# A change to a kernel

A Trainium2 kernel in Tile. Each change is traced through the code before it is run; then its result is given, and at the end why.

## The kernel

This version passes the check below. Parts that the changes do not touch are left out, as marked.

~~~python
import math
from contextlib import ExitStack
import concourse.bass as bass
import concourse.tile as tile
from concourse import mybir
from concourse.bass import ds
from concourse._compat import with_exitstack
F32 = mybir.dt.float32
F32R = mybir.dt.float32r
BF16 = mybir.dt.bfloat16
I32 = mybir.dt.int32
AF = mybir.ActivationFunctionType
OP = mybir.AluOpType
AX = mybir.AxisListType
PSUM = bass.MemoryType.PSUM
DRAM = bass.MemoryType.DRAM
EXP_LN = "natural_log_exp_and_others"
P = 128
NB = 125
H = 8
HD = 32
EPS = 1e-5
CLIP = 10.0
DEN_LO = 1e-25
DEN_HI = 1e30
EMAX = 75.0
def col(ap1d):
    return ap1d.rearrange("(p o) -> p o", o=1)
@with_exitstack
def tile_gnn(ctx: ExitStack, tc: tile.TileContext, x, src, dst,
# ... lines 31 to 33 left out
    N, C = x.shape
    E = src.shape[0]
    FF = W1.shape[0]
    NW = N // NB
    EB = E // NB
    SL = CAP * P
    NS = NW * CAP
    NHI = -(-N // P)
    H3 = 3 * NHI
    KC = C // P
    FC = FF // P
    TW = C + 2
    SW = 2 * C + 2
    QS = 1.0 / math.sqrt(HD)
    SCLIP = CLIP * math.sqrt(HD)
    assert NW * NB == N and EB * NB == E and KC == 2 and CAP % 2 == 0 and SL <= E
    const = ctx.enter_context(tc.tile_pool(name="const", bufs=1))
    dram = ctx.enter_context(tc.tile_pool(name="dram", bufs=1, space=DRAM))
    ctx.enter_context(tc.manual_schedule())
    kv_d = dram.tile([N, 2 * C], F32, name="kv_d")
    drow_d = dram.tile([NW, SL], BF16, name="drow_d")
    lrow_d = dram.tile([NW, SL], BF16, name="lrow_d")
    tab_d = dram.tile([N, SW], F32, name="tab_d")
    t_d = dram.tile([N, 2 * TW], F32, name="t_d")
    xe_d = dram.tile([NW, P, CAP, C], F32, name="xe_d")
    ident = const.tile([P, P], F32, name="ident")
    jp = const.tile([P, P], I32, name="jp")
    nc.gpsimd.iota(jp, pattern=[[1, P]], base=0, channel_multiplier=-1)
    nc.vector.tensor_scalar(ident, jp, 0.0, None, op0=OP.is_equal)
    iota_f = const.tile([P, P], F32, name="iota_f")
    nc.gpsimd.iota(iota_f, pattern=[[1, P]], base=0, channel_multiplier=0,
                   allow_small_or_imprecise_dtypes=True)
    iota_b = const.tile([P, P], BF16, name="iota_b")
    nc.vector.tensor_copy(iota_b, iota_f)
    iota_p = const.tile([P, 1], F32, name="iota_p")
    nc.gpsimd.iota(iota_p, pattern=[[0, 1]], base=0, channel_multiplier=1,
                   allow_small_or_imprecise_dtypes=True)
    wbase = const.tile([P, NW], F32, name="wbase")
    nc.gpsimd.iota(wbase, pattern=[[NB, NW]], base=0, channel_multiplier=0,
                   allow_small_or_imprecise_dtypes=True)
    ones_c = const.tile([P, 1], F32, name="ones_c")
    nc.vector.memset(ones_c, 1.0)
    ones_r = const.tile([1, P], F32, name="ones_r")
    nc.vector.memset(ones_r, 1.0)
    eps_c = const.tile([P, 1], F32, name="eps_c")
    nc.vector.memset(eps_c, EPS)
    c15 = const.tile([P, 1], F32, name="c15")
    nc.vector.memset(c15, 1.5)
    identb = const.tile([P, P], BF16, name="identb")
    nc.vector.tensor_copy(identb, ident)
    WkvT = const.tile([P, KC, 2 * C], F32, name="WkvT")
    WqT = const.tile([P, KC, C], F32, name="WqT")
    WpT = const.tile([P, KC, C], F32, name="WpT")
    W1T = const.tile([P, KC, FF], F32, name="W1T")
    W2T = const.tile([P, FC, C], F32, name="W2T")
    WsT = const.tile([P, KC, C], F32, name="WsT")
    WtT = const.tile([P, KC, TW], F32, name="WtT")
    WfcT = const.tile([P, KC, C], F32, name="WfcT")
    brow = const.tile([1, 4, C], F32, name="brow")
    b1p = const.tile([P, FC], F32, name="b1p")
    wat = const.tile([P, C], F32, name="wat")
    srcI = const.tile([P, NS], I32, name="srcI")
    rel = const.tile([P, NS], F32, name="rel")
    inw = const.tile([P, NS], F32, name="inw")
    flags = const.tile([1, 4], F32, name="flags")
    nc.vector.memset(flags, 0.0)
    def transpose_weight(wn, rows, dst_of, ps_pool, pool):
        R = rows // P
        cols = wn.shape[2]
        for k in range(cols // P):
            for r0 in range(0, R, 4):
                n = min(4, R - r0)
                ps = ps_pool.tile([P, 4, P], F32, name="wtp", bufs=2)
                for r in range(n):
                    nc.tensor.transpose(ps[:, r, :], wn[:, r0 + r, k * P:(k + 1) * P], ident)
                nc.scalar.activation(dst_of(k, r0 * P, n * P),
                                     ps[:, :n, :].rearrange("p r c -> p (r c)"), AF.Copy)
    with tc.tile_pool(name="su", bufs=2) as su, tc.tile_pool(name="sups", bufs=2, space=PSUM) as sups:
        def load_w(W, name):
            rows, cols = W.shape
            t = su.tile([P, rows // P, cols], F32, name=name, bufs=1)
            nc.sync.dma_start(t, W.rearrange("(r p) c -> p r c", p=P))
            return t
        dstI = su.tile([NB, EB], I32, name="dstI", bufs=1)
        nc.sync.dma_start(dstI, dst.rearrange("(p e) -> p e", p=NB))
        wk_n = load_w(Wk, "wk_n")
        wv_n = load_w(Wv, "wv_n")
        xin = su.tile([NB, NW, C], F32, name="xin", bufs=1)
        xv = x.rearrange("(w p) c -> p w c", p=NB)
        w0 = 0
        while w0 < NW:
            w1 = min(NW, w0 + 5)
            nc.sync.dma_start(xin[:, w0:w1, :], xv[:, w0:w1, :])
            w0 = w1
        bkv = su.tile([NB, 2, C], F32, name="bkv", bufs=1)
        nc.scalar.dma_start(bkv[:, 0, :], bk.partition_broadcast(NB))
        nc.scalar.dma_start(bkv[:, 1, :], bv.partition_broadcast(NB))
        for i, b in enumerate((bq, bp, b2, b_fc)):
            nc.scalar.dma_start(brow[:, i, :], b.rearrange("(o c) -> o c", o=1))
        nc.scalar.dma_start(wat, W_attn[0].partition_broadcast(P))
        transpose_weight(wk_n, C, lambda k, l, n: WkvT[:, k, l:l + n], sups, su)
        transpose_weight(wv_n, C, lambda k, l, n: WkvT[:, k, C + l:C + l + n], sups, su)
        dstF = su.tile([NB, EB], F32, name="dstF", bufs=1)
        nc.vector.tensor_copy(dstF, dstI)
        cnt = su.tile([NB, NW], F32, name="cnt", bufs=1)
        nc.vector.memset(cnt, 0.0)
        scr = su.tile([NB, EB], F32, name="scr", bufs=1)
        for w in range(1, NW):
            nc.vector.tensor_scalar(scr, dstF, float(NB * w), 0.0, op0=OP.is_lt, op1=OP.add,
                                    accum_out=cnt[:, w:w + 1])
        pso = sups.tile([1, NW], F32, name="misc", bufs=1)
        nc.tensor.matmul(pso, ones_c[:NB], cnt, start=True, stop=True)
        offI = su.tile([1, NW], I32, name="offI", bufs=1)
        nc.vector.tensor_scalar(offI, pso, float(E - SL), None, op0=OP.min)
        WG = 5
        for g0 in range(0, NW, WG):
            g1 = min(NW, g0 + WG)
            n = g1 - g0
            si = su.tile([CAP, WG, P], I32, name="si")
            di = su.tile([CAP, WG, P], I32, name="di")
# ... lines 154 to 157 left out
            sf = su.tile([CAP, WG, P], F32, name="sf")
            df = su.tile([CAP, WG, P], F32, name="df")
# ... lines 160 to 163 left out
            db = su.tile([CAP, WG, P], BF16, name="db")
            nc.vector.tensor_copy(db[:, :n], df[:, :n])
            nc.sync.dma_start(drow_d[g0:g1].rearrange("w (j p) -> j w p", p=P), db[:, :n])
            lI = su.tile([CAP, WG, P], I32, name="lI")
            nc.vector.tensor_scalar(lI[:, :n], si[:, :n], P - 1, None, op0=OP.bitwise_and)
            lb = su.tile([CAP, WG, P], BF16, name="lb")
            nc.vector.tensor_copy(lb[:, :n], lI[:, :n])
            nc.sync.dma_start(lrow_d[g0:g1].rearrange("w (j p) -> j w p", p=P), lb[:, :n])
            ps = sups.tile([P, 2, WG * CAP], F32, name="idxp", bufs=1)
# ... lines 173 to 178 left out
        for w in range(NW):
            if w % 2 == 0:
                m = min(2, NW - w)
                psx = sups.tile([P, 2, KC, NB], F32, name="psx")
                for i in range(m):
# ... lines 184 to 186 left out
                xT = su.tile([P, 2, KC, NB], F32, name="xT")
                nc.scalar.activation(xT[:, :m], psx[:, :m], AF.Copy)
            ps = sups.tile([NB, 2 * C], F32, name="pskv")
            for k in range(KC):
                nc.tensor.matmul(ps, xT[:, w % 2, k, :], WkvT[:, k, :], start=(k == 0), stop=(k == KC - 1))
            kvt = su.tile([NB, 2 * C], F32, name="kvt", bufs=3)
            nc.vector.tensor_tensor(kvt, ps, bkv.rearrange("p a c -> p (a c)"), op=OP.add)
            nc.scalar.dma_start(kv_p[:, w, :], kvt)
        nc.vector.tensor_scalar(inw, rel, 0.0, float(NB - 1), op0=OP.max, op1=OP.min)
        nc.vector.tensor_tensor(inw, inw, rel, op=OP.is_equal)
        cov = su.tile([P, 1], F32, name="cov", bufs=1)
        nc.vector.tensor_reduce(cov, inw, AX.X, OP.add)
        psc = sups.tile([1, 1], F32, name="misc", bufs=1)
        nc.tensor.matmul(psc, ones_c, cov, start=True, stop=True)
        nc.vector.tensor_scalar(flags[:, 0:1], psc, float(E), None, op0=OP.not_equal)
        wn = load_w(Wq, "wq_n")
        transpose_weight(wn, C, lambda k, l, n: WqT[:, k, l:l + n], sups, su)
        wn = load_w(Wp, "wp_n")
        transpose_weight(wn, C, lambda k, l, n: WpT[:, k, l:l + n], sups, su)
        wn = load_w(W1, "w1_n")
        transpose_weight(wn, FF, lambda k, l, n: W1T[:, k, l:l + n], sups, su)
        wn = su.tile([P, KC, FF], F32, name="w2_n", bufs=1)
# ... lines 209 to 214 left out
        wn = load_w(W_fc, "wf_n")
        transpose_weight(wn, C, lambda k, l, n: WfcT[:, k, l:l + n], sups, su)
        cols = su.tile([P, KC, 3], F32, name="cols", bufs=1)
        nc.scalar.dma_start(cols[:, :, 0], ln_g.rearrange("(k p) -> p k", p=P))
        nc.scalar.dma_start(cols[:, :, 1], ln_b.rearrange("(k p) -> p k", p=P))
        nc.scalar.dma_start(cols[:, :, 2], W_attn[0].rearrange("(k p) -> p k", p=P))
        b1c = su.tile([P, FC], F32, name="b1c", bufs=1)
        nc.scalar.dma_start(b1c, b1.rearrange("(f p) -> p f", p=P))
        psb = sups.tile([P, FC], F32, name="misc", bufs=1)
        for f in range(FC):
            for k in range(KC):
                nc.tensor.matmul(psb[:, f:f + 1], W1T[:, k, f * P:(f + 1) * P], cols[:, k, 1:2],
                                 start=(k == 0), stop=(k == KC - 1))
        nc.vector.tensor_tensor(b1p, psb, b1c, op=OP.add)
        for k in range(KC):
            nc.vector.tensor_scalar(W1T[:, k, :], W1T[:, k, :], cols[:, k, 0:1], None, op0=OP.mult)
        psu = sups.tile([P, KC], F32, name="misc", bufs=1)
        for k in range(KC):
# ... lines 233 to 235 left out
        nc.vector.memset(WtT[:, :, C:], 0.0)
        nc.vector.tensor_scalar(WtT[:, :, C], psu, 0.2, None, op0=OP.mult)
    def copy_act(o, i):
        nc.scalar.activation(o, i, AF.Copy)
    def layer_norm(pool, xin_, o):
        st = pool.tile([NB, 6], F32, name="lst")
        nc.vector.bn_stats(st, xin_)
        mv = pool.tile([NB, 2], F32, name="lmv")
        nc.vector.bn_aggr(mv, st)
        yield
        r = pool.tile([NB, 6], F32, name="lrr")
# ... lines 247 to 254 left out
        yield
        nc.vector.tensor_scalar(o, xin_, mv[:, 0:1], r[:, 5:6], op0=OP.subtract, op1=OP.mult)
        yield
    def transpose_rows(pool, pp, xin_, name):
        ps = pp.tile([P, KC, NB], F32, name="np", bufs=2)
        for k in range(KC):
            nc.tensor.transpose(ps[:, k, :], xin_[:, k * P:(k + 1) * P], ident[:NB, :NB])
        t = pool.tile([P, KC, NB], F32, name=name)
        copy_act(t, ps)
        return t
    def make_q(pool, pp, xw):
        xT = transpose_rows(pool, pp, xw, "qxT")
        yield None
        ps = pp.tile([NB, C], F32, name="np", bufs=2)
        for k in range(KC):
            nc.tensor.matmul(ps, xT[:, k, :], WqT[:, k, :], start=(k == 0), stop=False)
        nc.tensor.matmul(ps, ones_r[:, :NB], brow[:, 0, :], start=False, stop=True)
        q2 = pool.tile([NB, 2, C], F32, name="q2")
        nc.scalar.activation(q2[:, 0, :].bitcast(F32R), ps, AF.Copy)
        nc.vector.tensor_tensor(q2[:, 1, :].bitcast(F32R), ps, q2[:, 0, :], op=OP.subtract)
        yield q2
    def expand(ps, ohT, q2):
        nc.tensor.matmul(ps, ohT.bitcast(F32R), q2[:, 0, :].bitcast(F32R), start=True, stop=False)
        nc.tensor.matmul(ps, ohT.bitcast(F32R), q2[:, 1, :].bitcast(F32R), start=False, stop=True)
    def node_phase(pool, pp, acc, xw, tab_dst, t_dst):
        rd = pool.tile([NB, H], F32, name="rd")
        nc.vector.tensor_scalar(rd, acc[:, C:], 1e-6, None, op0=OP.max)
        nc.vector.reciprocal(rd, rd)
        wvn = pool.tile([NB, C], F32, name="wvn")
        nc.vector.tensor_tensor(wvn.rearrange("p (h d) -> p h d", h=H),
                                acc[:, :C].rearrange("p (h d) -> p h d", h=H),
                                rd[:, :, None].to_broadcast([NB, H, HD]), op=OP.mult)
        yield
        wT = transpose_rows(pool, pp, wvn, "nT")
        yield
        ps = pp.tile([NB, C], F32, name="np", bufs=2)
        for k in range(KC):
            nc.tensor.matmul(ps, wT[:, k, :], WpT[:, k, :], start=(k == 0), stop=False)
        nc.tensor.matmul(ps, ones_r[:, :NB], brow[:, 1, :], start=False, stop=True)
        xr = pool.tile([NB, C], F32, name="xr")
        nc.vector.tensor_tensor(xr, ps, xw, op=OP.add)
        yield
        xh = pool.tile([NB, C], F32, name="xh")
        yield from layer_norm(pool, xr, xh)
        nc.vector.tensor_tensor(xr, xr, xw, op=OP.add)
        hT = transpose_rows(pool, pp, xh, "nT")
        yield
        g = pool.tile([P, FC, NB], F32, name="gel")
        pss = []
        for f0 in range(0, FC, 4):
            ps = pp.tile([P, 4, P], F32, name="np", bufs=2)
# ... lines 306 to 313 left out
            nc.scalar.activation(g[:, f, :], pss[f // 4][:, f % 4, :NB], AF.Gelu, bias=b1p[:, f:f + 1])
        nc.scalar.preload_act_table_set(EXP_LN)
        yield
        ps = pp.tile([NB, C], F32, name="np", bufs=2)
        nc.tensor.matmul(ps, ones_r[:, :NB], brow[:, 2, :], start=True, stop=False)
        for f in range(FC):
            nc.tensor.matmul(ps, g[:, f, :], W2T[:, f, :], start=False, stop=(f == FC - 1))
            if f % 2:
                yield
        nc.vector.tensor_tensor(xr, ps, xr, op=OP.add)
        row = pool.tile([NB, SW], F32, name="row")
        yield from layer_norm(pool, xr, row[:, TW:])
        x1T = transpose_rows(pool, pp, row[:, TW:], "nT")
        yield
        pss = pp.tile([NB, C], F32, name="np", bufs=2)
# ... lines 329 to 331 left out
        pst = pp.tile([NB, TW], F32, name="np", bufs=2)
# ... lines 333 to 335 left out
        th = pool.tile([NB, 2, TW], F32, name="th")
        nc.scalar.activation(th[:, 0, :].bitcast(F32R), pst, AF.Copy)
        yield
        nc.vector.tensor_tensor(pss, pst[:, :C], row[:, :C], op=OP.add)
        nc.vector.tensor_tensor(th[:, 1, :].bitcast(F32R), pst, th[:, 0, :], op=OP.subtract)
        sl = pool.tile([NB, 1], F32, name="sl")
        nc.vector.scalar_tensor_tensor(wvn, pss, 0.0, wat[:NB], op0=OP.max, op1=OP.mult, accum_out=sl)
        nc.vector.scalar_tensor_tensor(row[:, C:C + 1], sl, -0.8, pst[:, C:C + 1],
                                       op0=OP.mult, op1=OP.subtract)
        nc.vector.memset(row[:, C + 1:C + 2], 0.0)
        nc.sync.dma_start(tab_dst, row)
        nc.sync.dma_start(t_dst, th.rearrange("p a c -> p (a c)"))
        yield
    def final_phase(pool, pp, agg, x1, out_dst):
        ag = pool.tile([NB, C], F32, name="ag")
        copy_act(ag, agg)
        yield
        aT = transpose_rows(pool, pp, ag, "aT")
        yield
        ps = pp.tile([NB, C], F32, name="np", bufs=2)
        for k in range(KC):
            nc.tensor.matmul(ps, aT[:, k, :], WfcT[:, k, :], start=(k == 0), stop=False)
        nc.tensor.matmul(ps, ones_r[:, :NB], brow[:, 3, :], start=False, stop=True)
        y = pool.tile([NB, C], F32, name="y")
        nc.vector.tensor_tensor(y, ps, x1, op=OP.add)
        o = pool.tile([NB, C], F32, name="o")
        yield from layer_norm(pool, y, o)
        nc.sync.dma_start(out_dst, o)
        yield
    def run_all(gen):
        r = None
        for v in gen:
            r = v
        return r
    def gather(o, table, idx):
        nc.gpsimd.indirect_dma_start(out=o, out_offset=None, in_=table,
                                     in_offset=bass.IndirectOffsetOnAxis(ap=idx, axis=0))
# ... lines 373 to 376 left out
    PR = CAP // 2
    class Background:
        def __init__(self):
            self.gens = []
        def add(self, gen):
            self.gens.append(gen)
            return gen
        def tick(self):
            if self.gens and next(self.gens[0], self) is self:
                self.gens.pop(0)
        def finish(self, gen):
            while gen in self.gens:
                self.tick()
        def drain(self):
            while self.gens:
                self.tick()
    GB = 4
    GROUPS = [(w, b, min(GB, CAP - b)) for w in range(NW) for b in range(0, CAP, GB)]
    GPW = -(-CAP // GB)
    def target_onehot(pool, w, o):
        rb = pool.tile([NB, SL], BF16, name="rb", bufs=1)
        nc.sync.dma_start(rb, drow_d[w].partition_broadcast(NB))
        yield
        nc.vector.tensor_scalar(o, rb, iota_p[:NB], None, op0=OP.is_equal)
        yield
    def fast_l0():
        with tc.tile_pool(name="l0", bufs=2) as pool, \
                tc.tile_pool(name="l0n", bufs=2) as npool, \
                tc.tile_pool(name="l0p", bufs=2, space=PSUM) as pp:
            Q, DT, XW, KVP, WVT, OT, OH, ACC, SC, ST = {}, {}, {}, {}, {}, {}, {}, {}, {}, {}
            NG = len(GROUPS)
            bg = Background()
            def prologue(w):
                XW[w] = npool.tile([NB, C], F32, name="xw", bufs=3)
                nc.sync.dma_start(XW[w], x_w[w])
                DT[w] = pool.tile([NB, SL], BF16, name="dt")
                yield from target_onehot(pool, w, DT[w])
                for v in make_q(npool, pp, XW[w]):
                    Q[w] = v
                    yield
            def issue_gather(i):
                w, b0, n = GROUPS[i]
                KVP[i] = pool.tile([P, GB, 2 * C], F32, name="kvp", bufs=4)
                for a in range(n):
                    c = w * CAP + b0 + a
                    gather(KVP[i][:, a, :], kv_d[:, :], srcI[:, c:c + 1])
            def onehot_t(i):
                w, b0, n = GROUPS[i]
                OT[i] = pool.tile([NB, GB * P], F32, name="ot", bufs=3)
                nc.scalar.activation(OT[i][:, :n * P].bitcast(F32R), DT[w][:, b0 * P:(b0 + n) * P], AF.Copy)
            def score_mm(i):
                w, b0, n = GROUPS[i]
                SC[i] = pp.tile([P, GB, C], F32, name="qe")
                for a in range(n):
                    expand(SC[i][:, a, :], OT[i][:, a * P:(a + 1) * P], Q[w])
            def onehot(i):
                w, b0, n = GROUPS[i]
                ps = pp.tile([P, GB, P], BF16, name="tp", bufs=1)
                for a in range(n):
                    nc.tensor.transpose(ps[:, a, :NB], DT[w][:, (b0 + a) * P:(b0 + a + 1) * P], identb[:NB, :NB])
                OH[i] = pool.tile([P, GB, P], F32, name="oh", bufs=4)
                copy_act(OH[i][:, :n, :NB], ps[:, :n, :NB])
            def products(i):
                n = GROUPS[i][2]
                ST[i] = pool.tile([P, GB, C], F32, name="pr")
                nc.vector.tensor_tensor(ST[i][:, :n], SC[i][:, :n], KVP[i][:, :n, :C], op=OP.mult)
            def head_sums(i):
                n = GROUPS[i][2]
                s = pool.tile([P, GB, H], F32, name="s", bufs=3)
                nc.vector.tensor_reduce(s[:, :n], ST[i][:, :n].rearrange("p a (h d) -> p a h d", h=H), AX.X, OP.add)
                ST[i] = s
            def exps(i):
                n = GROUPS[i][2]
                s = ST[i]
                nc.vector.tensor_scalar(s[:, :n], s[:, :n], SCLIP, -SCLIP, op0=OP.min, op1=OP.max)
                WVT[i] = pool.tile([P, GB, C + H], F32, name="wv", bufs=3)
                nc.scalar.activation(WVT[i][:, :n, C:], s[:, :n], AF.Exp, scale=QS)
            def weigh(i):
                n = GROUPS[i][2]
                wv = WVT[i]
                nc.vector.tensor_tensor(
                    wv[:, :n, :C].rearrange("p a (h d) -> p a h d", h=H),
                    KVP[i][:, :n, C:].rearrange("p a (h d) -> p a h d", h=H),
                    wv[:, :n, C:, None].to_broadcast([P, n, H, HD]), op=OP.mult)
            def segsum(i, lo, hi):
                w, b0, n = GROUPS[i]
                if b0 == 0 and lo == 0:
                    ACC[w] = pp.tile([NB, C + H], F32, name="acc", bufs=1)
                for a in range(lo, min(hi, n)):
                    nc.tensor.matmul(ACC[w], OH[i][:, a, :NB], WVT[i][:, a, :],
                                     start=(b0 + a == 0), stop=(b0 + a == CAP - 1))
                if lo < n <= hi and b0 + n == CAP:
                    g = node_phase(npool, pp, ACC[w], XW[w], tab_w[w], t_w[w])
                    next(g)
                    bg.add(g)
            nc.scalar.preload_act_table_set(EXP_LN)
            PRO = {0: bg.add(prologue(0))}
            bg.finish(PRO[0])
            AH = 3
            for i in range(min(AH, NG)):
                issue_gather(i)
            onehot_t(0)
            onehot_t(1)
            score_mm(0)
            onehot(0)
            for i in range(NG + 2):
                w, b0, n = GROUPS[min(i, NG - 1)]
                live = i < NG
                if live and b0 == 0 and w + 1 < NW:
                    PRO[w + 1] = bg.add(prologue(w + 1))
                if i + 2 < NG:
                    w2 = GROUPS[i + 2][0]
                    if w2 != w:
                        bg.finish(PRO[w2])
                    onehot_t(i + 2)
                if live:
                    products(i)
                if i >= 2:
                    segsum(i - 2, 0, 2)
                bg.tick()
                if live:
                    head_sums(i)
                if i >= 2:
                    segsum(i - 2, 2, GB)
                bg.tick()
                if 1 <= i <= NG:
                    weigh(i - 1)
                if i + AH < NG:
                    issue_gather(i + AH)
                if i + 1 < NG:
                    score_mm(i + 1)
                bg.tick()
                if live:
                    exps(i)
                if i + 1 < NG:
                    onehot(i + 1)
                bg.tick()
            bg.drain()
    wE = const.tile([P, NS], F32, name="wE")
    hib = const.tile([P, NHI * 0 + NS], BF16, name="hib")
    lof = const.tile([P, NS], F32, name="lof")
    rd3 = const.tile([P, 3, NHI], BF16, name="rd3")
    def split3(pool, o, v, tmp, shape):
        nc.vector.tensor_copy(o[0], v)
        nc.vector.tensor_tensor(tmp, v, o[0], op=OP.subtract)
        nc.vector.tensor_copy(o[1], tmp)
        nc.vector.tensor_tensor(tmp, tmp, o[1], op=OP.subtract)
        nc.vector.tensor_copy(o[2], tmp)
    def hi_onehot(pool, w):
        oh = pool.tile([P, CAP, NHI], BF16, name="ohh")
        nc.vector.tensor_tensor(oh, hib[:, w * CAP:(w + 1) * CAP, None].to_broadcast([P, CAP, NHI]),
                                iota_b[:, None, :NHI].to_broadcast([P, CAP, NHI]), op=OP.is_equal)
        return oh
    def fast_l1a():
        with tc.tile_pool(name="la", bufs=2) as pool, \
                tc.tile_pool(name="lap", bufs=2, space=PSUM) as pp, \
                tc.tile_pool(name="lad", bufs=1, space=PSUM) as pd:
            hI = pool.tile([P, NS], I32, name="hI", bufs=1)
# ... lines 535 to 538 left out
            den = pd.tile([P, H3], F32, name="den")
            NP_ = NW * PR
            SR, OT, TH, R, E2 = {}, {}, {}, {}, {}
            def prologue(w):
                TH[w] = pool.tile([NB, 2, TW], F32, name="th")
                nc.sync.dma_start(TH[w].rearrange("p a c -> p (a c)"), t_w[w])
                rb = pool.tile([NB, SL], BF16, name="rb", bufs=1)
                nc.sync.dma_start(rb, drow_d[w].partition_broadcast(NB))
                R[w] = pool.tile([P, CAP], F32, name="R")
                E2[w] = pool.tile([P, CAP], F32, name="E2")
                yield
                ot = pool.tile([NB, SL], F32, name="ot")
                OT[w] = ot
                n = 4
                st = SL // n
                for i in range(n):
                    nc.vector.tensor_scalar(ot[:, i * st:(i + 1) * st].bitcast(F32R),
                                            rb[:, i * st:(i + 1) * st], iota_p[:NB], None,
                                            op0=OP.is_equal)
                    yield
            def issue_gather(i):
                SR[i] = pool.tile([P, 2, SW], F32, name="sr", bufs=6)
                w, j = divmod(i, PR)
                for a in range(2):
                    b = w * CAP + 2 * j + a
                    gather(SR[i][:, a, :], tab_d[:, :], srcI[:, b:b + 1])
            def block(i):
# ... lines 566 to 568 left out
                ps = pp.tile([P, 2, 512], F32, name="z")
                for a in range(2):
                    b = 2 * j + a
                    oh = OT[w][:, b * P:(b + 1) * P].bitcast(F32R)
                    nc.tensor.matmul(ps[:, a, :TW], oh, TH[w][:, 0, :].bitcast(F32R), start=True, stop=False)
                    nc.tensor.matmul(ps[:, a, :TW], oh, TH[w][:, 1, :].bitcast(F32R), start=False, stop=False)
                    nc.tensor.matmul(ps[:, a, :TW], ident, sr[:, a, :TW], start=False, stop=True)
                for a in range(2):
                    junk = pool.tile([P, C], BF16, name="junk")
                    nc.vector.scalar_tensor_tensor(junk, ps[:, a, :C], 0.0, wat, op0=OP.max, op1=OP.mult,
                                                   accum_out=R[w][:, 2 * j + a:2 * j + a + 1])
                nc.scalar.activation(E2[w][:, 2 * j:2 * j + 2], ps[:, :, C], AF.Copy)
            def window_end(w):
                s = slice(w * CAP, (w + 1) * CAP)
                e = pool.tile([P, CAP], F32, name="e")
                nc.vector.scalar_tensor_tensor(e, R[w], 0.8, E2[w], op0=OP.mult, op1=OP.add)
                nc.vector.tensor_scalar(e, e, EMAX, None, op0=OP.min)
                ex = pool.tile([P, CAP], F32, name="ex")
                nc.scalar.activation(ex, e, AF.Exp)
                oh = hi_onehot(pool, w)
                yield
                nc.vector.tensor_tensor(wE[:, s], ex, inw[:, s], op=OP.mult)
                w3 = pool.tile([P, CAP, 3], BF16, name="w3")
                split3(pool, [w3[:, :, k] for k in range(3)], wE[:, s], ex, None)
                yield
                r3 = pool.tile([P, CAP, 3, NHI], BF16, name="r3")
                for k in range(3):
                    nc.vector.tensor_tensor(r3[:, :, k, :], oh, w3[:, :, k:k + 1].to_broadcast([P, CAP, NHI]),
                                            op=OP.mult)
                    yield
                for b in range(CAP):
                    lo = pool.tile([P, P], BF16, name="lo", bufs=3)
                    nc.vector.tensor_scalar(lo, iota_b, lof[:, w * CAP + b:w * CAP + b + 1], None,
                                            op0=OP.is_equal)
                    nc.tensor.matmul(den, lo, r3[:, b].rearrange("p a c -> p (a c)"),
                                     start=(w == 0 and b == 0), stop=(w == NW - 1 and b == CAP - 1))
                    if b % 2:
                        yield
            run_all(prologue(0))
            bg = []
            AH = 4
            for i in range(min(AH, NP_)):
                issue_gather(i)
            for i in range(NP_):
                w, j = divmod(i, PR)
                if j == 2 and w + 1 < NW:
                    bg.append(prologue(w + 1))
                if i + AH < NP_:
# ... lines 617 to 629 left out
            d1 = pool.tile([P, NHI], F32, name="d1", bufs=1)
            nc.vector.tensor_copy(d1, den[:, :NHI])
            nc.vector.tensor_tensor(d1, d1, den[:, NHI:2 * NHI], op=OP.add)
            nc.vector.tensor_tensor(d1, d1, den[:, 2 * NHI:], op=OP.add)
            nid = pool.tile([P, NHI], F32, name="nid", bufs=1)
            nc.gpsimd.iota(nid, pattern=[[P, NHI]], base=0, channel_multiplier=1,
                           allow_small_or_imprecise_dtypes=True)
            nc.vector.tensor_scalar(nid, nid, float(N), None, op0=OP.is_ge)
            nc.vector.tensor_tensor(d1, d1, nid, op=OP.add)
            ok = pool.tile([P, 2, NHI], F32, name="ok", bufs=1)
            nc.vector.tensor_scalar(ok[:, 0], d1, DEN_LO, None, op0=OP.is_ge)
            nc.vector.tensor_scalar(ok[:, 1], d1, DEN_HI, None, op0=OP.is_le)
            okc = pool.tile([P, 1], F32, name="okc", bufs=1)
            nc.vector.tensor_reduce(okc, ok.rearrange("p a c -> p (a c)"), AX.X, OP.add)
            pso = pd.tile([1, 1], F32, name="pso")
            nc.tensor.matmul(pso, ones_c, okc, start=True, stop=True)
            nc.vector.tensor_scalar(flags[:, 1:2], pso, float(2 * P * NHI), None, op0=OP.not_equal)
            nc.vector.tensor_scalar(d1, d1, DEN_LO, None, op0=OP.max)
            rdn = pool.tile([P, NHI], F32, name="rdn", bufs=1)
            nc.vector.reciprocal(rdn, d1)
            split3(pool, [rd3[:, k, :] for k in range(3)], rdn, d1, None)
    def fast_l1b():
        G = 6
        with tc.tile_pool(name="lb", bufs=2) as pool, \
                tc.tile_pool(name="lbp", bufs=2, space=PSUM) as pp:
            AL, X1 = {}, {}
            def prologue(w):
                X1[w] = pool.tile([NB, C], F32, name="x1", bufs=3)
                nc.sync.dma_start(X1[w], tab_w[w][:, TW:])
                rb = pool.tile([P, SL], BF16, name="rb")
                nc.sync.dma_start(rb, lrow_d[w].partition_broadcast(P))
                oh = hi_onehot(pool, w)
                yield
                ot = pool.tile([P, SL], BF16, name="ot")
                nc.vector.tensor_scalar(ot, rb, iota_p, None, op0=OP.is_equal)
                yield
                rE = pool.tile([P, CAP], F32, name="rE")
                for b0 in range(0, CAP, G):
                    n = min(G, CAP - b0)
                    ps = pp.tile([P, G, 3, NHI], F32, name="rp")
                    for b in range(n):
                        nc.tensor.matmul(ps[:, b].rearrange("p a c -> p (a c)"), ot[:, (b0 + b) * P:(b0 + b + 1) * P],
                                         rd3.rearrange("p a c -> p (a c)"), start=True, stop=True)
                    m = pool.tile([P, G, 3, NHI], F32, name="m")
                    nc.vector.tensor_tensor(m[:, :n], ps[:, :n],
                                            oh[:, b0:b0 + n, None, :].to_broadcast([P, n, 3, NHI]),
                                            op=OP.mult)
                    nc.vector.tensor_reduce(rE[:, b0:b0 + n], m[:, :n].rearrange("p b a c -> p b (a c)"), AX.X, OP.add)
                    yield
                AL[w] = pool.tile([P, CAP], F32, name="al")
                nc.vector.tensor_tensor(AL[w], rE, wE[:, w * CAP:(w + 1) * CAP], op=OP.mult)
                yield
            BL = 4
            bg = []
            run_all(prologue(0))
            for w in range(NW):
                if w + 1 < NW:
                    bg.append(prologue(w + 1))
                acc = pp.tile([NB, C], F32, name="acc")
                for b0 in range(0, CAP, BL):
                    n = min(BL, CAP - b0)
                    xe = pool.tile([P, BL, C], F32, name="xe", bufs=4)
                    nc.sync.dma_start(xe[:, :n, :], xe_d[w][:, b0:b0 + n, :])
                    for b in range(b0, b0 + n):
                        A = pool.tile([P, P], F32, name="A", bufs=4)
                        c = w * CAP + b
                        nc.vector.tensor_scalar(A[:, :NB], iota_f[:, :NB], rel[:, c:c + 1], AL[w][:, b:b + 1],
                                                op0=OP.is_equal, op1=OP.mult)
                        nc.tensor.matmul(acc, A[:, :NB], xe[:, b - b0, :], start=(b == 0), stop=(b == CAP - 1))
# ... lines 699 to 708 left out
    def general():
        e_d = dram.tile([E], F32, name="e_d")
        m_d = dram.tile([N, 2], F32, name="m_d")
        def advance(wb):
            nc.vector.tensor_scalar(wb, wb, float(NB), None, op0=OP.add)
        def edge_ids(pool, j):
            ids = pool.tile([NB, 2], I32, name="ids")
            nc.sync.dma_start(ids[:, 0:1], col(src[ds(j * NB, NB)]))
            nc.sync.dma_start(ids[:, 1:2], col(dst[ds(j * NB, NB)]))
            return ids
        def one_hot(pool, oh, ids, wb):
            rl = pool.tile([NB, 1], F32, name="rl")
            nc.vector.tensor_tensor(rl, ids, wb, op=OP.subtract)
            nc.vector.tensor_scalar(oh, iota_f[:NB, :NB], rl, None, op0=OP.is_equal)
            return rl
        with tc.tile_pool(name="g0", bufs=1) as pool, tc.tile_pool(name="g0p", bufs=1, space=PSUM) as pp:
            wb = pool.tile([NB, 1], F32, name="wb")
            nc.vector.memset(wb, 0.0)
            oh = pool.tile([P, NB], F32, name="oh")
            nc.vector.memset(oh, 0.0)
            with tc.For_i(0, NW, 1) as w:
                xw = pool.tile([NB, C], F32, name="xw")
                nc.sync.dma_start(xw, x[ds(w * NB, NB), :])
                q2 = run_all(make_q(pool, pp, xw))
                acc = pool.tile([NB, C + H], F32, name="acc")
                nc.vector.memset(acc, 0.0)
                with tc.For_i(0, EB, 1) as j:
                    ids = edge_ids(pool, j)
                    kvp = pool.tile([NB, 2 * C], F32, name="kvp")
                    gather(kvp, kv_d[:, :], ids[:, 0:1])
                    one_hot(pool, oh[:NB], ids[:, 1:2], wb)
                    pt = pp.tile([NB, P], F32, name="pt")
                    nc.tensor.transpose(pt, oh, ident)
                    ohT = pool.tile([NB, P], F32, name="ohT")
                    nc.scalar.activation(ohT.bitcast(F32R), pt, AF.Copy)
                    pq = pp.tile([P, C], F32, name="pq")
                    expand(pq, ohT, q2)
                    pr = pool.tile([NB, C], F32, name="pr")
                    nc.vector.tensor_tensor(pr, pq[:NB], kvp[:, :C], op=OP.mult)
                    s = pool.tile([NB, H], F32, name="s")
                    nc.vector.tensor_reduce(s, pr.rearrange("p (h d) -> p h d", h=H), AX.X, OP.add)
                    nc.vector.tensor_scalar(s, s, SCLIP, -SCLIP, op0=OP.min, op1=OP.max)
                    wv = pool.tile([NB, C + H], F32, name="wv")
# ... lines 752 to 755 left out
                    pa = pp.tile([NB, C + H], F32, name="pa")
# ... lines 757 to 760 left out
        with tc.tile_pool(name="g1", bufs=1) as pool, tc.tile_pool(name="g1p", bufs=1, space=PSUM) as pp:
            with tc.For_i(0, EB, 1) as j:
                ids = edge_ids(pool, j)
                sr = pool.tile([NB, SW], F32, name="sr")
                gather(sr, tab_d[:, :], ids[:, 0:1])
                tg = pool.tile([NB, 2 * TW], F32, name="tg")
                gather(tg, t_d[:, :], ids[:, 1:2])
                z = pool.tile([NB, TW], F32, name="z")
                nc.vector.tensor_tensor(z, tg[:, :TW], tg[:, TW:], op=OP.add)
                nc.vector.tensor_tensor(z, z, sr[:, :TW], op=OP.add)
                junk = pool.tile([NB, C], F32, name="junk")
                r = pool.tile([NB, 1], F32, name="r")
                nc.vector.scalar_tensor_tensor(junk, z[:, :C], 0.0, wat[:NB], op0=OP.max, op1=OP.mult,
                                               accum_out=r)
                e = pool.tile([NB, 1], F32, name="e")
                nc.vector.scalar_tensor_tensor(e, r, 0.8, z[:, C:C + 1], op0=OP.mult, op1=OP.add)
                nc.sync.dma_start(col(e_d[ds(j * NB, NB)]), e)
            wb = pool.tile([NB, 1], F32, name="wb")
            nc.vector.memset(wb, 0.0)
            oh = pool.tile([NB, NB], F32, name="oh")
            rm = pool.tile([NB, NB], F32, name="rm")
            den = pool.tile([NB, 1], F32, name="den")
            mrow = pool.tile([NB, NB], F32, name="mrow")
            def edge_scores(j):
                ids = edge_ids(pool, j)
                e = pool.tile([NB, 1], F32, name="e")
                nc.sync.dma_start(e, col(e_d[ds(j * NB, NB)]))
                return ids, e
            with tc.For_i(0, NW, 1) as w:
                nc.vector.memset(rm, -3e38)
                with tc.For_i(0, EB, 1) as j:
                    ids, e = edge_scores(j)
                    one_hot(pool, oh, ids[:, 0:1], wb)
                    u = pool.tile([NB, NB], F32, name="u")
# ... lines 795 to 797 left out
                pt = pp.tile([NB, NB], F32, name="pt")
                nc.tensor.transpose(pt, rm, ident[:NB, :NB])
                md = pool.tile([NB, 2], F32, name="md")
                nc.vector.tensor_reduce(md[:, 0:1], pt, AX.X, OP.max)
                pm = pp.tile([NB, NB], F32, name="pm")
# ... lines 803 to 805 left out
                with tc.For_i(0, EB, 1) as j:
                    ids, e = edge_scores(j)
                    one_hot(pool, oh, ids[:, 0:1], wb)
                    u = pool.tile([NB, NB], F32, name="u")
                    me = pool.tile([NB, 1], F32, name="me")
                    nc.vector.scalar_tensor_tensor(u, oh, 1.0, mrow, op0=OP.mult, op1=OP.mult, accum_out=me)
                    nc.vector.tensor_scalar(e, e, me, 0.0, op0=OP.subtract, op1=OP.min)
                    ex = pool.tile([NB, 1], F32, name="ex")
                    nc.scalar.activation(ex, e, AF.Exp)
                    pd = pp.tile([NB, 1], F32, name="pd")
# ... lines 816 to 821 left out
            wb = pool.tile([NB, 1], F32, name="wb2")
            nc.vector.memset(wb, 0.0)
            acc = pool.tile([NB, C], F32, name="acc")
            with tc.For_i(0, NW, 1) as w:
                nc.vector.memset(acc, 0.0)
                x1 = pool.tile([NB, C], F32, name="x1")
                nc.sync.dma_start(x1, tab_d[ds(w * NB, NB), TW:])
                with tc.For_i(0, EB, 1) as j:
                    ids, e = edge_scores(j)
                    sr = pool.tile([NB, SW], F32, name="sr")
                    gather(sr, tab_d[:, :], ids[:, 0:1])
                    mg = pool.tile([NB, 2], F32, name="mg")
                    gather(mg, m_d[:, :], ids[:, 0:1])
                    al = pool.tile([NB, 1], F32, name="al")
# ... lines 836 to 839 left out
                    A = pool.tile([NB, NB], F32, name="A")
                    nc.vector.tensor_scalar(A, oh, al, None, op0=OP.mult)
                    pa = pp.tile([NB, C], F32, name="pa")
# ... lines 843 to 849 left out
    bad = const.tile([1, 2], I32, name="bad")
# ... lines 851 to 854 left out
_INS = ['x', 'src', 'dst', 'L0_gnn_Wq', 'L0_gnn_bq', 'L0_gnn_Wk', 'L0_gnn_bk', 'L0_gnn_Wv', 'L0_gnn_bv',
        'L0_gnn_Wp', 'L0_gnn_bp', 'L0_gnn_ln_g', 'L0_gnn_ln_b', 'L0_gnn_W1', 'L0_gnn_b1', 'L0_gnn_W2',
        'L0_gnn_b2', 'L1_gnn_W_s', 'L1_gnn_W_t', 'L1_gnn_W_attn', 'L1_gnn_W_fc', 'L1_gnn_b_fc']
def kernel(**inputs):
# ... lines 859 to 863 left out
    for name in _INS:
        a = _np.ascontiguousarray(inputs[name])
        arrays[f"in_{name}"] = a
        args.append(nc.dram_tensor(f"in_{name}", a.shape, mybir.dt.from_np(a.dtype), kind="ExternalInput").ap())
    shape = arrays["in_x"].shape
    args.append(nc.dram_tensor("out_0", shape, F32, kind="ExternalOutput").ap())
# ... lines 870 to 874 left out
~~~

## The check

Each version is built for the chip and then run in the instruction-level simulator with its race detector on. The run must end, and the outputs must be finite and agree with the reference within bounds. A version can fail by a data race, a semaphore race, a deadlock, NaN or inf, wrong values, a read of memory that it has not written, or a refusal by the build. The simulator fills memory that was never written with NaN and refuses most reads of bytes that still belong to an earlier tile. Tile gives a tile its slot at its first write; tiles of one tag take their slots in the order in which the code first writes them, while other ready work may be reordered; a deadlock over slots is found when the kernel is built.

## Change 1, to the kernel above

~~~diff
--- before.py
+++ after.py
@@ -68,13 +68,15 @@
     iota_p = const.tile([P, 1], F32, name="iota_p")
     nc.gpsimd.iota(iota_p, pattern=[[0, 1]], base=0, channel_multiplier=1,
                    allow_small_or_imprecise_dtypes=True)
+    iota_n = const.tile([P, 1], F32, name="iota_n")
+    nc.vector.tensor_scalar(iota_n, iota_p, -1.0, 1.0, op0=OP.mult, op1=OP.add)
     wbase = const.tile([P, NW], F32, name="wbase")
     nc.gpsimd.iota(wbase, pattern=[[NB, NW]], base=0, channel_multiplier=0,
                    allow_small_or_imprecise_dtypes=True)
     ones_c = const.tile([P, 1], F32, name="ones_c")
     nc.vector.memset(ones_c, 1.0)
-    ones_r = const.tile([1, P], F32, name="ones_r")
-    nc.vector.memset(ones_r, 1.0)
+    ones_r = const.tile([2, P], F32, name="ones_r")
+    nc.vector.tensor_scalar(ones_r.bitcast(F32R), iota_f[:2], 0.0, None, op0=OP.is_ge)
     eps_c = const.tile([P, 1], F32, name="eps_c")
     nc.vector.memset(eps_c, EPS)
     c15 = const.tile([P, 1], F32, name="c15")
@@ -89,7 +91,7 @@
     WsT = const.tile([P, KC, C], F32, name="WsT")
     WtT = const.tile([P, KC, TW], F32, name="WtT")
     WfcT = const.tile([P, KC, C], F32, name="WfcT")
-    brow = const.tile([1, 4, C], F32, name="brow")
+    brow = const.tile([2, 4, C], F32, name="brow")
     b1p = const.tile([P, FC], F32, name="b1p")
     wat = const.tile([P, C], F32, name="wat")
     srcI = const.tile([P, NS], I32, name="srcI")
@@ -128,9 +130,15 @@
         bkv = su.tile([NB, 2, C], F32, name="bkv", bufs=1)
         nc.scalar.dma_start(bkv[:, 0, :], bk.partition_broadcast(NB))
         nc.scalar.dma_start(bkv[:, 1, :], bv.partition_broadcast(NB))
+        bro = su.tile([2, 2, 4, C], F32, name="bro", bufs=1)
         for i, b in enumerate((bq, bp, b2, b_fc)):
-            nc.scalar.dma_start(brow[:, i, :], b.rearrange("(o c) -> o c", o=1))
+            nc.scalar.dma_start(bro[:, 0, i, :], b.partition_broadcast(2))
         nc.scalar.dma_start(wat, W_attn[0].partition_broadcast(P))
+        nc.vector.tensor_copy(bro[:, 1].bitcast(F32R), bro[:, 0])
+        nc.vector.scalar_tensor_tensor(bro[:, 0], bro[:, 1], -1.0, bro[:, 0], op0=OP.mult, op1=OP.add)
+        nc.vector.tensor_scalar(bro[:, 0], bro[:, 0], iota_p[:2], None, op0=OP.mult)
+        nc.vector.tensor_scalar(bro[:, 1], bro[:, 1], iota_n[:2], None, op0=OP.mult)
+        nc.vector.tensor_tensor(brow.bitcast(F32R), bro[:, 0], bro[:, 1], op=OP.add)
         transpose_weight(wk_n, C, lambda k, l, n: WkvT[:, k, l:l + n], sups, su)
         transpose_weight(wv_n, C, lambda k, l, n: WkvT[:, k, C + l:C + l + n], sups, su)
         dstF = su.tile([NB, EB], F32, name="dstF", bufs=1)
@@ -262,13 +270,16 @@
         t = pool.tile([P, KC, NB], F32, name=name)
         copy_act(t, ps)
         return t
+    def biased(pp, i):
+        np_ = pp.tile([P, C], F32, name="np", bufs=2)
+        nc.tensor.matmul(np_, ones_r.bitcast(F32R), brow[:, i, :].bitcast(F32R), start=True, stop=False)
+        return np_[:NB]
     def make_q(pool, pp, xw):
         xT = transpose_rows(pool, pp, xw, "qxT")
         yield None
-        ps = pp.tile([NB, C], F32, name="np", bufs=2)
+        ps = biased(pp, 0)
         for k in range(KC):
-            nc.tensor.matmul(ps, xT[:, k, :], WqT[:, k, :], start=(k == 0), stop=False)
-        nc.tensor.matmul(ps, ones_r[:, :NB], brow[:, 0, :], start=False, stop=True)
+            nc.tensor.matmul(ps, xT[:, k, :], WqT[:, k, :], start=False, stop=(k == KC - 1))
         q2 = pool.tile([NB, 2, C], F32, name="q2")
         nc.scalar.activation(q2[:, 0, :].bitcast(F32R), ps, AF.Copy)
         nc.vector.tensor_tensor(q2[:, 1, :].bitcast(F32R), ps, q2[:, 0, :], op=OP.subtract)
@@ -287,10 +298,9 @@
         yield
         wT = transpose_rows(pool, pp, wvn, "nT")
         yield
-        ps = pp.tile([NB, C], F32, name="np", bufs=2)
+        ps = biased(pp, 1)
         for k in range(KC):
-            nc.tensor.matmul(ps, wT[:, k, :], WpT[:, k, :], start=(k == 0), stop=False)
-        nc.tensor.matmul(ps, ones_r[:, :NB], brow[:, 1, :], start=False, stop=True)
+            nc.tensor.matmul(ps, wT[:, k, :], WpT[:, k, :], start=False, stop=(k == KC - 1))
         xr = pool.tile([NB, C], F32, name="xr")
         nc.vector.tensor_tensor(xr, ps, xw, op=OP.add)
         yield
@@ -314,8 +324,7 @@
             nc.scalar.activation(g[:, f, :], pss[f // 4][:, f % 4, :NB], AF.Gelu, bias=b1p[:, f:f + 1])
         nc.scalar.preload_act_table_set(EXP_LN)
         yield
-        ps = pp.tile([NB, C], F32, name="np", bufs=2)
-        nc.tensor.matmul(ps, ones_r[:, :NB], brow[:, 2, :], start=True, stop=False)
+        ps = biased(pp, 2)
         for f in range(FC):
             nc.tensor.matmul(ps, g[:, f, :], W2T[:, f, :], start=False, stop=(f == FC - 1))
             if f % 2:
@@ -352,10 +361,9 @@
         yield
         aT = transpose_rows(pool, pp, ag, "aT")
         yield
-        ps = pp.tile([NB, C], F32, name="np", bufs=2)
+        ps = biased(pp, 3)
         for k in range(KC):
-            nc.tensor.matmul(ps, aT[:, k, :], WfcT[:, k, :], start=(k == 0), stop=False)
-        nc.tensor.matmul(ps, ones_r[:, :NB], brow[:, 3, :], start=False, stop=True)
+            nc.tensor.matmul(ps, aT[:, k, :], WfcT[:, k, :], start=False, stop=(k == KC - 1))
         y = pool.tile([NB, C], F32, name="y")
         nc.vector.tensor_tensor(y, ps, x1, op=OP.add)
         o = pool.tile([NB, C], F32, name="o")
@@ -416,13 +424,13 @@
                     yield
             def issue_gather(i):
                 w, b0, n = GROUPS[i]
-                KVP[i] = pool.tile([P, GB, 2 * C], F32, name="kvp", bufs=4)
+                KVP[i] = pool.tile([P, GB, 2 * C], F32, name="kvp", bufs=6)
                 for a in range(n):
                     c = w * CAP + b0 + a
                     gather(KVP[i][:, a, :], kv_d[:, :], srcI[:, c:c + 1])
             def onehot_t(i):
                 w, b0, n = GROUPS[i]
-                OT[i] = pool.tile([NB, GB * P], F32, name="ot", bufs=3)
+                OT[i] = pool.tile([NB, GB * P], F32, name="ot", bufs=4)
                 nc.scalar.activation(OT[i][:, :n * P].bitcast(F32R), DT[w][:, b0 * P:(b0 + n) * P], AF.Copy)
             def score_mm(i):
                 w, b0, n = GROUPS[i]
@@ -434,7 +442,7 @@
                 ps = pp.tile([P, GB, P], BF16, name="tp", bufs=1)
                 for a in range(n):
                     nc.tensor.transpose(ps[:, a, :NB], DT[w][:, (b0 + a) * P:(b0 + a + 1) * P], identb[:NB, :NB])
-                OH[i] = pool.tile([P, GB, P], F32, name="oh", bufs=4)
+                OH[i] = pool.tile([P, GB, P], F32, name="oh", bufs=2)
                 copy_act(OH[i][:, :n, :NB], ps[:, :n, :NB])
             def products(i):
                 n = GROUPS[i][2]
@@ -449,7 +457,7 @@
                 n = GROUPS[i][2]
                 s = ST[i]
                 nc.vector.tensor_scalar(s[:, :n], s[:, :n], SCLIP, -SCLIP, op0=OP.min, op1=OP.max)
-                WVT[i] = pool.tile([P, GB, C + H], F32, name="wv", bufs=3)
+                WVT[i] = pool.tile([P, GB, C + H], F32, name="wv", bufs=5)
                 nc.scalar.activation(WVT[i][:, :n, C:], s[:, :n], AF.Exp, scale=QS)
             def weigh(i):
                 n = GROUPS[i][2]
@@ -475,41 +483,39 @@
             AH = 3
             for i in range(min(AH, NG)):
                 issue_gather(i)
-            onehot_t(0)
-            onehot_t(1)
+            for i in range(3):
+                onehot_t(i)
             score_mm(0)
-            onehot(0)
-            for i in range(NG + 2):
+            for i in range(NG + 3):
+                live = i < NG
                 w, b0, n = GROUPS[min(i, NG - 1)]
-                live = i < NG
                 if live and b0 == 0 and w + 1 < NW:
                     PRO[w + 1] = bg.add(prologue(w + 1))
-                if i + 2 < NG:
-                    w2 = GROUPS[i + 2][0]
+                if i + 3 < NG:
+                    w2 = GROUPS[i + 3][0]
                     if w2 != w:
                         bg.finish(PRO[w2])
-                    onehot_t(i + 2)
+                    onehot_t(i + 3)
+                if i + 1 < NG:
+                    score_mm(i + 1)
                 if live:
                     products(i)
-                if i >= 2:
-                    segsum(i - 2, 0, 2)
                 bg.tick()
+                if i >= 3:
+                    segsum(i - 3, 0, 2)
                 if live:
                     head_sums(i)
-                if i >= 2:
-                    segsum(i - 2, 2, GB)
                 bg.tick()
-                if 1 <= i <= NG:
-                    weigh(i - 1)
+                if i >= 3:
+                    segsum(i - 3, 2, GB)
+                if 2 <= i < NG + 2:
+                    onehot(i - 2)
+                    weigh(i - 2)
                 if i + AH < NG:
                     issue_gather(i + AH)
-                if i + 1 < NG:
-                    score_mm(i + 1)
                 bg.tick()
                 if live:
                     exps(i)
-                if i + 1 < NG:
-                    onehot(i + 1)
                 bg.tick()
             bg.drain()
     wE = const.tile([P, NS], F32, name="wE")
~~~

### Trace

1. The diff, in order:
- `iota_n` [P,1] is added. `ones_r` becomes [2,P], written as F32R.
- `brow` becomes [2,4,C]. A staging tile `bro` [2,2,4,C] is added, with four DMAs into it and five Vector operations.
- `biased` allocates tag `np` as [P,C] and opens each group with a K=2 F32R matmul. It serves `make_q`, `node_phase` (twice) and `final_phase`.
- In `fast_l0`: `kvp` bufs 4→6, `ot` 3→4, `oh` 4→2, `wv` 3→5.
- The loop is re-timed: three `onehot_t` up front, `score_mm(i+1)` before `products(i)`, `onehot(i-2)` with `weigh(i-2)`, `segsum(i-3)`, `NG + 3` trips. Tag `dt` keeps bufs=2.

2. Do the bias rows hold the right values? `iota_n` is 1-p, so partitions 0 and 1 hold 1 and 0, while `iota_p` holds 0 and 1. `bro[:,1]` is the rounded bias hi, and `bro[:,0]` becomes b-hi. After the two scalings, row 0 of `brow` is hi and row 1 is the residual. `ones_r` is `iota_f >= 0`, which is 1 everywhere. The product is hi + residual, so the split is right. `bro[:,0]` is written by DMA on both partitions for all four i before its first read.

3. Are the new operands legal? All Vector inputs here are in SBUF and start at partition 0. Both F32R matmul operands come from writes through `bitcast(F32R)`. The output is [128,256] F32, 1024 bytes in one bank. The following matmuls have start=False onto `np_[:NB]`, inside the region that the first one set, so they add on 125 partitions. Rows 125..127 are never read. The last matmul, k=KC-1 or, after `biased(pp, 2)`, f=FC-1, carries stop. Unseen lines that may use `ones_r` are not printed and are left alone.

4. Space: `bro` takes 2*4*256*4 = 8192 bytes in `su`. In l0, `kvp` adds 2*8192, `ot` 2048 and `wv` 2*4224, and `oh` drops 2*2048, a net of +22784 bytes. NW, CAP and FF are not printed, so no total can be formed. PSUM in l0 is np 2 + qe 2*2 + tp 1 + acc 1 = 8 banks, unchanged.

5. Rotating tags in the new loop, at trip i:
- `kvp`: gather(i+3) reuses KVP[i-3], last read by weigh(i-3) in trip i-1.
- `ot`: onehot_t(i+3) reuses OT[i-1], read by score_mm(i-1) in trip i-2.
- `wv`: exps(i) reuses WVT[i-5], last read by segsum in trip i-2.
- `oh`: onehot(i-2) reuses OH[i-4], read by segsum(i-4) in trip i-1.
- `qe`: score_mm(i+1) reuses SC[i-1], read by products in trip i-1.
All of these releases come earlier in the written order.
- `acc`: window w+1 first writes one trip after the last segsum of w, and `next(g)` has already traced the reads of `acc[:, C:]` and `acc[:, :C]`.

6. Last trips: i=NG+2 runs segsum(NG-1), while onehot and weigh run up to i=NG+1, hence up to NG-1. Every group is covered. First trips: onehot(0) and weigh(0) run at i=2, and segsum(0) at i=3, reading OH[0] and WVT[0]. Exps(0) was at i=0.

7. Who reads `dt`, and until when? Readers are `onehot_t` (early) and `onehot`, whose line is `nc.tensor.transpose(ps[:, a, :NB], DT[w][...], identb...)`. Before the change `onehot(i + 1)` ran in trip i, so window 0's last transpose was written in trip GPW-2. Now group GPW-1 is transposed in trip GPW+1, and GPW-2 in trip GPW. DT[0] is thus still needed two trips into window 1.

8. When does DT[2] want a slot? At i=GPW, `b0 == 0` gives `PRO[2] = bg.add(prologue(2))`. Is something ahead of it in `bg.gens` that would delay it? Prologue(1) was completed by `bg.finish(PRO[w2])` when i+3 reached window 1. Node_phase(0) is added only by segsum(GPW-1), at i=GPW+2. The queue is empty, so prologue(2) is stepped at once. The first tick of trip GPW loads XW[2], makes the DT[2] tile and loads `rb`. The second tick traces `nc.vector.tensor_scalar(o, rb, iota_p[:NB], None, op0=OP.is_equal)`, the first write of DT[2]. Trip GPW's `onehot(i - 2)` stands after that tick.

9. Can that write get a slot? With bufs=2, DT[0] and DT[1] hold both. DT[1] has its later users, so the slot in question is DT[0]'s, released only after all its accessors: the transposes of groups GPW-2 and GPW-1. The wait is on work written later. Could it still be met because the PE is a different engine?
- onehot(GPW-2) needs only PE work already fed and the single `tp` slot, freed by an earlier ScalarE copy. It can run.
- onehot(GPW-1) is in trip GPW+1, behind `segsum(i - 3, ...)` for group GPW-2 on the PE. That matmul reads WVT[GPW-2], whose first C columns come from `weigh(GPW-2)` on VectorE.
- weigh(GPW-2) is written in trip GPW after the second tick, so it stands behind the DT[2] write on VectorE.

10. The cycle is: DT[2] write → release of DT[0] → transpose of GPW-1 → PE order behind segsum(GPW-2) → weigh(GPW-2) → VectorE order behind the DT[2] write. Could reordering open it? The kernel enters `tc.manual_schedule()`, which points to the written order being kept, and the Trainium skill states that VectorE's queue is strict FIFO and matmuls start and complete in program order. Nothing in the printed lines lets weigh pass the blocked write. It needs NW of at least 3 and windows of a few groups, as the window batching by 5 suggests.

11. `xw` (bufs=3) and `q2` (bufs=2): XW[w+2] takes XW[w-1], and node_phase(w-1) is ahead of that prologue in the queue. Q[w+2] takes Q[w], whose last score_mm is at trip start(w+1)-2. Neither adds a cycle.

12. Weighing: bias algebra, F32R operands, PSUM groups and the resized tags hold. The one broken lifetime is `dt`, whose bufs did not grow with two more trips of use. It is met deterministically at window 1's first trip, when slots are assigned, so the forecast is a deadlock over slots found when the kernel is built.

Verdict before the run: it deadlocks (chance of passing: 7 in 100).

### Result

The version deadlocked.

~~~text
DeadlockException: Deadlock detected!
Tile dt_1464 (needed by I-1471, InstTensorScalarPtr from kernel.py::408) is waiting for a slot of tag 'dt' (without tag= or offset=, a tile's tag is its name) of pool 'l0' (bufs=2); all of that tag's slots are held by dt_1011, dt_1096.
Tile kvp_1535 (needed by I-1538, InstDMACopy from kernel.py::379) is waiting for a slot of tag 'kvp' (without tag= or offset=, a tile's tag is its name) of pool 'l0' (bufs=6); all of that tag's slots are held by kvp_1271, kvp_1314, kvp_1351, kvp_1390, kvp_1433, kvp_1482.
If the tiles on a line above must be live at the same time, raise bufs= for their tag or give some of them another tag.
  line 876, in kernel: with tile.TileContext(nc) as tc:
~~~

## Trying a fix

Steps 7 to 10 found this: `dt_1464` is DT[2], and `dt_1011`, `dt_1096` are DT[0], DT[1]. The `kvp_1535` line follows from it, since its slot awaits a `weigh` queued behind I-1471. The later `onehot(i - 2)` needs a third `dt` slot.

~~~diff
--- before.py
+++ after.py
@@ -418,5 +418,5 @@
                 XW[w] = npool.tile([NB, C], F32, name="xw", bufs=3)
                 nc.sync.dma_start(XW[w], x_w[w])
-                DT[w] = pool.tile([NB, SL], BF16, name="dt")
+                DT[w] = pool.tile([NB, SL], BF16, name="dt", bufs=3)
                 yield from target_onehot(pool, w, DT[w])
                 for v in make_q(npool, pp, XW[w]):
~~~

With three slots DT[2] is written beside DT[0] and DT[1]. DT[3] comes no earlier than trip 2*GPW, after DT[0]'s last transpose in trip GPW+1 when GPW is at least 2. Six `kvp` slots then suffice, because `weigh(i - 2)` precedes the gather and leaves five live. The added 256*CAP bytes per partition are the main risk, with CAP unprinted; numerical errors hidden by the deadlock are a lesser one. Chance of passing: 87 in 100.

The patched version was refused by the build.

~~~text
ValueError: Not enough space for pool "l0n" with 33.25 kb per partition, max_allocated=0 in MemoryType.SB. There was 28.375 kb per partition left
  Pool allocated at kernel.py:412
  line 877, in kernel: tile_gnn(tc, *args)
~~~

### A second try, on top of the first

The run shows the first patch fell short: no deadlock over `dt` is reported, but its third slot does not fit. Pool `l0n` needs 33.25 kb per partition and 28.375 kb is left, so 4.875 kb is missing. The version with `dt` bufs=2 got past this allocation. The change itself raised `kvp`, a tile of 4*512*4 = 8192 bytes, to six slots. In trip i the gather of group i+3 is written after `weigh(i - 2)`, the last reader of KVP[i-2]. Groups i-1 to i+3 are then live, so five slots serve the written order and the sixth only lets a gather start earlier. A repair that keeps `dt` at three has to free 4.875 kb. One `wv` slot gives 4.125 kb and one `ot` slot 2 kb; one `kvp` slot gives 8 kb.

~~~diff
--- before.py
+++ after.py
@@ -425,5 +425,5 @@
             def issue_gather(i):
                 w, b0, n = GROUPS[i]
-                KVP[i] = pool.tile([P, GB, 2 * C], F32, name="kvp", bufs=6)
+                KVP[i] = pool.tile([P, GB, 2 * C], F32, name="kvp", bufs=5)
                 for a in range(n):
                     c = w * CAP + b0 + a
~~~

Space left for `l0n` rises to 36.375 kb against 33.25 kb. The gather of group i+3 takes KVP[i-2]'s slot, whose last reader stands earlier in the same trip, so no new cycle arises. The third `dt` slot stays. That the earlier version fitted means the slot costs at least 4.875 kb, so CAP is at least 20 and GPW at least 5, which suits the `dt` count. Wrong values that the build failures hid remain the main risk. Chance of passing: 90 in 100.

The patched version passed the check.

The patched version passes, so three `dt` slots close the lifetime and the space then holds; it was not run on a chip. The build of the first patch stopped at the allocation, before any ordering, so only this run shows that the `dt` deadlock is gone. This cures the fault. It gives up the second of the change's two extra `kvp` slots: the gather of group i+3 now waits for `weigh(i - 2)` of its own trip, where six slots asked only for the trip before. Whether five `kvp` slots leave every planned overlap is not shown.

## Why change 1 failed

A tile's first write can be ordered only when its slot is free, and a slot frees after all uses of the tile that holds it; the check's text gives the first half, and the runs fit the second. So no use of the old tile may depend on work queued behind that write. In the original kernel `onehot(i + 1)` put window 0's last transpose in trip GPW-2, before prologue(2), and two slots were enough.

The first try met a second rule: all slots of the pools open together must fit in a partition, so a slot that does not fit in the space left has to be paid for elsewhere, here by a `kvp` slot that the written order does not need.

On a chip. The build stops while the instructions are being ordered, so no program exists and nothing reaches a chip.

The trace in hindsight. The forecast was right, by the right cause. Steps 7 to 10 decided it.

Step 12 is false in "two more trips of use": the last transpose moved from trip GPW-2 to GPW+1, three trips. Step 8 is also wrong about what completed prologue(1): it has four yields, so the four ticks of trip 0 and the first tick of trip 1 exhaust it. With GPW at least 5, by the second try's arithmetic, `bg.finish` came in trip 2 or later with nothing left to do. The queue is empty at trip GPW either way.

Step 10 rested on a guess that `tc.manual_schedule()` keeps written order; the deadlock supports it. It also guessed that NW is at least 3, which the third `dt` tile in the message confirms. Step 4's space total stayed open: change 1 alone fitted, since its build got as far as the ordering, but the first try shows that a third `dt` slot on top did not. The patched version fits with one `kvp` slot fewer. Step 4's 22784 bytes and 8 banks and the slot reuse of step 5 recount correctly for change 1.

To carry over. When a pipeline change moves a tile's last use to a later trip, compare that trip with the one that first writes the tile taking its slot, also for tags whose `bufs` the change leaves alone. Then check whether that use depends on work queued behind the write. Before adding a slot as the cure, count the space that is left.
